# A change to a kernel

A Trainium2 kernel in raw Bass. Each change is traced through the code before it is run; then its result is given, and at the end why.

## The inputs

From the reference program:

~~~python
kernel_name = 'mk_gnn_resnorm_d4_gnn_r8_b9cd20'
~~~

The reference program's inputs, by name, type and shape:

~~~text
x: float32 [6250, 96]
src: int32 [106250]
dst: int32 [106250]
edge_attr_4: float32 [106250, 4]
edge_weight: float32 [106250]
L0_gnn_W1: float32 [96, 96]
L0_gnn_b1: float32 [96]
L0_gnn_W2: float32 [96, 96]
L0_gnn_b2: float32 [96]
L1_gnn_Wl1: float32 [96, 96]
L1_gnn_bl1: float32 [96]
L1_gnn_Wr1: float32 [96, 96]
L1_gnn_Wl2: float32 [96, 96]
L1_gnn_bl2: float32 [96]
L1_gnn_Wr2: float32 [96, 96]
L2_gnn_mlp_w: float32 [96, 192]
L2_gnn_mlp_b: float32 [96]
L3_gnn_W_node: float32 [96, 96]
L3_gnn_b_node: float32 [96]
L3_gnn_g_node: float32 [96]
L3_gnn_beta_node: float32 [96]
L3_gnn_W_edge: float32 [4, 96]
L3_gnn_b_edge: float32 [96]
L3_gnn_g_edge: float32 [96]
L3_gnn_beta_edge: float32 [96]
L3_gnn_W_msg: float32 [288, 96]
L3_gnn_b_msg: float32 [96]
L3_gnn_g_msg: float32 [96]
L3_gnn_beta_msg: float32 [96]
~~~

## The kernel

This version passes the check below. Parts that the changes do not touch are left out, as marked.

~~~python
import concourse.bass as bass
from concourse import mybir
from contextlib import ExitStack
def build(nc, x, pairs, weight_rows, edges, tails, mats_dram, rows_dram, bias_rows, cols, w_edge, out, N, E, F, FE):
    mats = list(mats_dram)
    fp32, bf16, fp16, i32 = mybir.dt.float32, mybir.dt.bfloat16, mybir.dt.float16, mybir.dt.int32
    ALU, ACT, AX = mybir.AluOpType, mybir.ActivationFunctionType, mybir.AxisListType
    P, U = 128, 8
    GE = P * U
    NG = -(-E // GE)
    NG += -NG % 4
    NT = NG * U
# ... lines 13 to 29 left out
    NV, NVT = 10, N // (10 * WN)
# ... lines 31 to 35 left out
    NBLK, GFIRST = 39, 80
    NODE0 = NBLK * BW
    NGATH = NG - GFIRST
    NTILE = NBLK * VW
    GT = GFIRST * U
    assert NODE0 <= N and NGATH > 0
    WBLK, WFIRST = 20, 40
# ... lines 43 to 45 left out
    assert WBLK % 2 == 0 and PB * 4 <= 1024 and NVW * NVT <= 512 and NODEW <= NODE0 and WFIRST <= GFIRST
    ctx = ExitStack()
    with ctx:
# ... lines 49 to 52 left out
        def sem(name):
            return ctx.enter_context(nc.semaphore(name))
# ... lines 55 to 64 left out
        idx_all = sb("idx_all", [P, NG, U], i32)
# ... lines 66 to 92 left out
        gather_base = sb("gather_base", [1, NG - GFIRST], i32)
# ... lines 94 to 269 left out
        with nc.Block() as block:
            @block.vector
            def _(eng):
# ... lines 273 to 324 left out
                link(nc.vector.tensor_scalar(gathB, grpB[:, GFIRST:NG], float(NODE0 - P), None, ALU.max))
# ... lines 326 to 336 left out
                link(nc.vector.tensor_reduce(top, ps23[0:1, 4, 0:GFIRST], AX.X, ALU.max))
# ... lines 338 to 401 left out
            def _(eng):
                eng.memset(dst_i[:, FT:NT], int(FAR)).then_inc(s_pad, 1)
                eng.memset(flat(idx_all[:, :, :])[:, FT:NT], 0).then_inc(s_pad, 1)
# ... lines 405 to 430 left out
                def fetch_runs(h, after):
                    eng.wait_ge(s_dve, after)
                    eng.sem_inc(loop_gate, 1)
                    for v in range(h * HV, (h + 1) * HV):
                        eng.indirect_dma_start(
                            out=runs_i[0:NVT, v * 2 * P:(v + 1) * 2 * P], out_offset=None, in_=pairs[:, :],
                            in_offset=bass.IndirectOffsetOnAxis(ap=start_i[0:NVT, v:v + 1], axis=0)).then_inc(s_fetch[h], 16)
# ... lines 438 to 443 left out
            def _(eng):
# ... lines 445 to 450 left out
                eng.dma_start(flat(idx_all[:, :, :])[:, 0:FT], edges["src"]).then_inc(s_src, 16)
                eng.dma_start(flat(idx_all[:, :, :])[0:RT, FT:FT + 1], tails["src"].rearrange("(p u) -> p u", u=1)).then_inc(s_src, 16)
# ... lines 453 to 463 left out
                    for u in range(UH):
                        o = (c * UH + u) * FE
                        eng.dma_start(wf[o:o + FE, u, :], w_edge).then_inc(s_w, 16)
                eng.wait_ge(s_w, 16 * (2 + len(mats) + len(BIAS_ROW) + len(cols) + PARTS * UH))
                eng.wait_ge(s_src, 32)
                eng.wait_ge(s_act, 18)
                eng.dma_start(ea6_dram[:, :], ea6.rearrange("p g c -> p (g c)")).then_inc(s_ea6, 16)
            @block.tensor
            def _(eng):
                eng.wait_ge(s_const, 7)
                eng.wait_ge(s_dve, step["groups"])
                nc.tensor.transpose(ps01[0:NG, 0, :], gmin, ident[:, :])
                nc.tensor.transpose(ps01[0:NG, 4, :], gmax, ident[:, :]).then_inc(s_pe, 1)
                eng.wait_ge(s_dve, step["spread"])
                nc.tensor.matmul(ps23[:, 0, 0:NG], spread_in[0:NG, 0, :], ident[0:NG, 0:NG], start=True, stop=True)
                nc.tensor.matmul(ps23[:, 4, 0:NG], spread_in[0:NG, 1, :], ident[0:NG, 0:NG], start=True, stop=True).then_inc(s_pe, 1)
                eng.wait_ge(s_bias, 16 * len(bias_rows))
                eng.wait_ge(s_mask, 4)
                nc.tensor.matmul(flat(ps45[:, 0:4, :])[:, 0:5 * F], ones_row[0:1, :], brow[0:1, 0:5, :].rearrange("a b f -> a (b f)"),
                                 start=True, stop=True).then_inc(s_pe, 1)
                for h in range(2):
                    for i, (name, source) in enumerate((("rel", run_c), ("src", run_d))):
                        eng.wait_ge(s_dve, step[name, h])
                        if i:
                            eng.wait_ge(s_bias, 16 * len(bias_rows) + 1)
                        for v in range(h * HV, (h + 1) * HV):
                            last = nc.tensor.transpose(bank_of(windows_ps[i], v), source[0:NVT, v * P:(v + 1) * P], ident[0:NVT, 0:NVT])
                        if h:
                            last.then_inc(s_pe, 1)
                eng.wait_ge(s_dve, step["cover"])
                for h in range(2):
                    last = nc.tensor.matmul(cover_ps, cover[0:NVT, h:h + 1], one_col[0:NVT, :], start=h == 0, stop=h == 1)
                last.then_inc(s_pe, 1)
                eng.wait_ge(s_dve, step["ok"])
                nc.tensor.matmul(ok_ps, ones_row[0:1, :], ok, start=True, stop=True).then_inc(s_pe, 1)
            @block.scalar
            def _(eng):
                eng.wait_ge(s_dve, step["first"])
                for v in range(NV):
                    if v:
                        eng.wait_ge(s_sign, v)
                    nc.scalar.activation(first_lt, first_f, ACT.Sign, bias=bound_lo[:, v:v + 1], scale=-1.0,
                                         accum_out=within[:, v:v + 1]).then_inc(s_sign, 1)
                eng.wait_ge(s_pad, 5)
                eng.wait_ge(s_ea, 32)
                for part, src4, after in ((0, ea_all, 0), (1, ea_rest, 1), (2, ea_rest, 2)):
                    if after:
                        eng.wait_ge(s_less, after)
                    for h in range(2):
                        nc.scalar.activation(ea_h[h][:, :, part, :], src4.rearrange("p g (h c) -> p g h c", h=2)[:, :, h, :],
                                             ACT.Copy).then_inc(s_act, 1)
                    eng.wait_ge(s_act, 2 * part + 2)
                for dest, part in ((3, 0), (4, 1), (5, 0)):
                    for h in range(2):
                        nc.scalar.activation(ea_h[h][:, :, dest, :], ea_h[h][:, :, part, :], ACT.Copy).then_inc(s_act, 2)
                eng.wait_ge(s_pe, 3)
                nc.scalar.activation(flat(bias_all[:, :, :]), flat(ps45[:, 0:4, :])[:, 0:5 * F], ACT.Copy).then_inc(s_bias, 1)
                eng.wait_ge(s_bias, 16 * len(bias_rows) + 1)
        def passes(eng):
            return eng.value_load(kcnt[0:1, 0:1], min_val=1, max_val=MAXW)
        def strays(eng):
            return eng.value_load(scnt[0:1, 0:1], min_val=1, max_val=MAXK * NG)
        def one_hot(eng, dest, g, offsets):
            return nc.vector.tensor_tensor(dest, offsets[:, :].unsqueeze(1).to_broadcast([P, U, P]),
                                           dstrel[:, bass.ds(g, 1), :].rearrange("p a u -> p (a u)").unsqueeze(2).to_broadcast([P, U, P]),
                                           ALU.is_equal)
        def start_pass(link):
            link(nc.vector.tensor_scalar(basek_i[0:1, :], base_run[0:1, :], float(NP), None, ALU.min))
        def end_pass(link):
            link(nc.vector.tensor_scalar(base_run[0:1, :], base_run[0:1, :], float(WIN), None, ALU.add))
            link(nc.vector.tensor_scalar(iotak[:, :], iotak[:, :], float(WIN), None, ALU.add))
        def start_phase(link, target):
            link(nc.vector.memset(target[:, :], 0.0))
            link(nc.vector.tensor_copy(iotak[:, :], iota0[:, :]))
            link(nc.vector.tensor_copy(base_run[0:1, :], base_row[0:1, :]))
            link.eng.sem_inc(loop_gate, 1)
        def accumulate(eng, target, g, ps):
            at = eng.value_load(basek_i[0:1, bass.ds(g, 1)], min_val=0, max_val=NP)
            return lambda: nc.vector.tensor_tensor(target[:, bass.ds(at, WIN)], target[:, bass.ds(at, WIN)], ps, ALU.add)
        keys_up, built, evac = sem("keys_up"), sem("built"), sem("evac")
        hot_up, counted, deg_rows, placed, sums_up, acc = sem("hot_up"), sem("counted"), sem("deg_rows"), sem("placed"), sem("sums_up"), sem("acc")
        blk_out = [sem(f"blk_out{i}") for i in range(3)]
        blk_in = [sem(f"blk_in{i}") for i in range(3)]
        got = [sem(f"got{i}") for i in range(3)]
        applied, zeroed, turned, turn_up, gathot_up = sem("applied"), sem("zeroed"), sem("turned"), sem("turn_up"), sem("gathot_up")
        deg_T, deg_up, deg_sd, deg_out = sem("deg_T"), sem("deg_up"), sem("deg_sd"), sem("deg_out")
        deg_in = sem("deg_in")
        rows_up, hi_up, rem_up, mid_up, parts_up = sem("rows_up"), sem("hi_up"), sem("rem_up"), sem("mid_up"), sem("parts_up")
        stored, parts_out = sem("stored"), sem("parts_out")
        keys_out, w_runs, ea_in = sem("keys_out"), sem("w_runs"), [sem(f"ea_in{i}") for i in range(2)]
        prod, prod_read, e_link = sem("prod"), sem("prod_read"), sem("e_link")
        centre, squared, sd_up = sem("centre"), sem("squared"), sem("sd_up")
        inv_link, s_back, s_rest = sem("inv_link"), sem("s_back"), sem("s_rest")
        rb_T, rb_x, rb_mm, rb_done, rb_link = sem("rb_T"), sem("rb_x"), sem("rb_mm"), sem("rb_done"), sem("rb_link")
        l_idx, l_hot, l_sum, l_acc, l_link = sem("l_idx"), sem("l_hot"), sem("l_sum"), sem("l_acc"), sem("l_link")
        ROUNDS = 5
        l_rows = [sem(f"l_rows{r}") for r in range(1, ROUNDS)]
        LAYER = {1: "L0W1", 2: "L0W2", 3: "L1Wl1T", 4: "L1Wl2T"}
        NODE_W = {3: "L1Wr1T", 4: "L1Wr2T"}
        NU = NBLK + NGATH
        spots = [(k + 1.2) * NBLK / (NGATH + 0.4) for k in range(NGATH)]
        spots[0:2] = [3.5, 4.5]
        order = sorted([(i + 1.0, 0, i) for i in range(NBLK)] + [(spots[k], 1, k) for k in range(NGATH)])
        UNITS = [(kind == 0, i) for _, kind, i in order]
        SPOT = [[p for p, (is_block, i) in enumerate(UNITS) if is_block == want] for want in (False, True)]
        def unit_at(r, p):
            return (r - 1) * NU + p
        def gather_end(kk):
            r, k = divmod(kk, NGATH)
            return r * NU + SPOT[0][k] + 1
        def block_end(m):
            r, i = divmod(m, NBLK)
            return r * NU + SPOT[1][i] + 1
        STRAY, RB_FIRST, RB_STEP = 4, 7, 2
        EARLY = NODE0 - P
        NEARLY = EARLY // CW
        EARLY_AT = {SPOT[1][-(-(c + 1) * CW // BW) - 1] + 3 + (c == 0) * 8: c for c in range(NEARLY)}
        assert max(EARLY_AT) < NU - 1 and min(EARLY_AT) >= RB_FIRST + RB_STEP * (NCH - 1) + 2 and len(EARLY_AT) == NEARLY
        STRAY_GATHER = sum(p <= STRAY + 1 for p in SPOT[0]) - 1
        PRE, AHEAD = 7, 6
        HOTS_AT = {}
        for k in range(1, NGATH):
            p = SPOT[0][k - 1] + 1
            assert UNITS[p][0] and p < SPOT[0][k]
            HOTS_AT[p] = k
        assert STRAY + 2 < RB_FIRST and 0 < STRAY_GATHER < NGATH
        rem3 = [work[i][:, 0:CB * F].rearrange("p (b f) -> p b f", f=F) for i in (0, 2)]
        PROW = U * 3 * F // 2
        gat_rows = [work_all[:, i * PROW:(i + 1) * PROW].bitcast(bf16).rearrange("p (u c) -> p u c", c=3 * F) for i in range(3)]
        l_rel = small[:, U:2 * U]
        l_ps = [ps6[0:F + 1, P:2 * P], ps7[0:F + 1, P:2 * P]]
        hot = work_all[:, 0:NP // 2].bitcast(bf16)
        HALF = -(-4 * CW // WN)
        row_ps = [ps01, ps23, ps45]
        degT_ps = ps45[:, 4, 0:NB]
        apply_ps = [flat(ps45[:, 0:4, :])[:, 0:3 * F], flat(ps45[:, 4:8, :])[:, 0:3 * F]]
        place_ps = [ps6[0:F + 1, 0:P], ps7[0:F + 1, 0:P]]
        turn_ps = ps67
        s1, v1 = [small[:, 16 + 8 * i:16 + 8 * i + CB] for i in range(2)], [small[:, 32 + 8 * i:32 + 8 * i + CB] for i in range(2)]
        def bc(ap):
            return ap.unsqueeze(2).to_broadcast([P, CB, F])
        def rows_of(r):
            return X if r in (3, 5) else TAB
        def rb_chunk(p, at):
            c, rest = divmod(p - at, RB_STEP)
            return c if rest == 0 and 0 <= c < NCH else None
        def unit_rows(n):
            return BW if UNITS[n % NU][0] else P
        def evac_of(t):
            g, k = divmod(t, VW)
            return g * EV + k // 4, k % 4
        with nc.Block() as block:
            @block.sync
            def _(eng):
                eng.wait_ge(l_acc, strays(eng) + 1)
                eng.dma_start(degrow.rearrange("(a b) p -> a (b p)", a=1), aggT[0:1, 0:NP]).then_inc(deg_out, 16)
                eng.wait_ge(deg_out, 16)
                eng.dma_start(deg_rows_sb, degrow).then_inc(deg_in, 16)
                def store_parts(n):
                    c = n % NCH
                    eng.wait_ge(parts_up, n + 1)
                    eng.dma_start(parts_dram[c * CW:(c + 1) * CW, :].rearrange("(b p) f -> p b f", p=P), Hs[:, c * CB:(c + 1) * CB, :]).then_inc(parts_out, 16)
                for c in range(NCH):
                    store_parts(c)
                eng.wait_ge(kw_link, 5)
                eng.dma_start(keys_dram[:, :], key_w[:, 0:NTW]).then_inc(keys_out, 16)
                eng.dma_start(slos_dram[:, :], slo_w[:, 0:NTW]).then_inc(keys_out, 16)
                for g in range(NBLK):
                    eng.wait_ge(evac, EV * (g + 1))
                    eng.dma_start(blocks_dram[g:g + 1, :, :].rearrange("a p c -> (a p) c"), flat(blk[g % 3])).then_inc(blk_out[g % 3], 16)
                for i in range(3):
                    eng.wait_ge(blk_out[i], 16 * ((NBLK - i + 2) // 3))
                def load(m):
                    g = m % NBLK
                    eng.wait_ge(applied, block_end(m - 3))
                    eng.dma_start(flat(blk[m % 3]), blocks_dram[g:g + 1, :, :].rearrange("a p c -> (a p) c")).then_inc(blk_in[m % 3], 16)
                for r in range(2, ROUNDS):
                    for g in range(3):
                        load((r - 1) * NBLK + g)
                    for c in range(NCH):
                        store_parts((r - 1) * NCH + c)
                    for g in range(3, NBLK):
                        load((r - 1) * NBLK + g)
                def store_table(c):
                    eng.wait_ge(rows_up, (ROUNDS - 1) * NCH + c + 1)
                    eng.dma_start(table[c * CW:(c + 1) * CW, :].rearrange("(b p) f -> p b f", p=P), X[:, c * CB:(c + 1) * CB, :]).then_inc(stored, 16)
                for c in range(NEARLY):
                    store_table(c)
                eng.wait_ge(applied, (ROUNDS - 1) * NU)
                eng.wait_ge(keys_out, 32)
                eng.dma_start(wkey, keys_dram[:, :]).then_inc(s_back, 16)
                eng.dma_start(wslo_h, slos_dram[:, :]).then_inc(s_back, 16)
                eng.dma_start(dst_w[:, 0:FT - WFIRST * U], edges["dst"][:, WFIRST * U:FT]).then_inc(s_back, 16)
                eng.dma_start(dst_w[0:RT, FT - WFIRST * U:FT + 1 - WFIRST * U], tails["dst"].rearrange("(p u) -> p u", u=1)).then_inc(s_back, 16)
                eng.wait_ge(zeroed, 8 + 2 * NCH)
                eng.dma_start(flat(ew_all)[:, 0:FT], edges["ew"]).then_inc(s_back, 16)
                eng.dma_start(flat(ew_all)[0:RT, FT:FT + 1], tails["ew"].rearrange("(p u) -> p u", u=1)).then_inc(s_back, 16)
                for i in range(2):
                    eng.dma_start(ea_ring[i].rearrange("p g c -> p (g c)"), ea6_dram[:, i * EPC * 2 * KE:(i + 1) * EPC * 2 * KE]).then_inc(ea_in[i], 16)
                for c in range(NEARLY, NCH):
                    store_table(c)
                eng.wait_ge(stored, 16 * NCH)
                eng.wait_ge(parts_out, 16 * NCH * (ROUNDS - 1))
            @block.gpsimd
            def _(eng):
                S = strays(eng)
                nc.gpsimd.memset(aggX[:, NP:AW], 0.0).then_inc(zeroed, 1)
                nc.gpsimd.memset(hot[:, N:NP], 0.0).then_inc(zeroed, 1)
                nc.gpsimd.memset(l_rows_sb[:, :, 0:F + 1], 1.0).then_inc(zeroed, 1)
                def rem(n):
                    c = n % NCH
                    r, b = n // NCH + 1, slice(c * CB, (c + 1) * CB)
                    eng.wait_ge(hi_up, n + 1)
                    if n >= 2:
                        eng.wait_ge(parts_up, n - 1)
                    nc.gpsimd.tensor_tensor(rem3[n % 2], rows_of(r)[:, b, :], Hs[:, b, 0:F], ALU.subtract).then_inc(rem_up, 1)
                def low(n):
                    c = n % NCH
                    b = slice(c * CB, (c + 1) * CB)
                    eng.wait_ge(mid_up, n + 1)
                    nc.gpsimd.tensor_tensor(Hs[:, b, 2 * F:3 * F], rem3[n % 2], Hs[:, b, F:2 * F], ALU.subtract).then_inc(parts_up, 1)
                def split_all(r):
                    for c in range(NCH):
                        if r > 1 and c >= NEARLY:
                            low(r * NCH + c - 1)
                            rem(r * NCH + c)
                        else:
                            rem(r * NCH + c)
                            if c:
                                low(r * NCH + c - 1)
                    low(r * NCH + NCH - 1)
                def gather(r, k):
                    kk = (r - 1) * NGATH + k
# ... lines 697 to 702 stand in the diff
                def stray_rows(r):
                    with eng.Fori(0, S) as i:
                        n = i + S * (r - 1)
                        eng.wait_ge(l_sum, n + S)
                        nc.gpsimd.tensor_copy(l_idx_sb[:, :], idx_all[:, bass.ds(i % NG, 1), :].rearrange("p a u -> p (a u)")).then_inc(l_idx, 1)
                        eng.wait_ge(l_idx, n + 1)
                        eng.sem_inc(loop_gate, 1)
                        for u in range(U):
                            eng.indirect_dma_start(
                                out=l_rows_sb[:, u, :], out_offset=None, in_=parts_dram[:, :],
                                in_offset=bass.IndirectOffsetOnAxis(ap=l_idx_sb[:, u:u + 1], axis=0)).then_inc(l_rows[r - 1], 16)
                eng.wait_ge(deg_T, 1)
                eng.wait_ge(deg_out, 16)
                nc.gpsimd.memset(aggT[:, NP:AW], 0.0).then_inc(zeroed, 1)
                split_all(0)
                for r in range(1, ROUNDS):
                    eng.wait_ge(parts_out, 16 * NCH * r)
                    for k in range(NGATH):
                        gather(r, k)
                        if k == STRAY_GATHER:
                            stray_rows(r)
                    if r < ROUNDS - 1:
                        eng.wait_ge(applied, r * NU)
                        split_all(r)
                eng.wait_ge(applied, (ROUNDS - 1) * NU)
                nc.gpsimd.memset(flat(ew_all)[:, FT:NT], 0.0).then_inc(zeroed, 1)
                eng.sem_inc(loop_gate, 1)
                for v in range(NVW):
                    eng.indirect_dma_start(
                        out=wruns[0:NVT, v * P:(v + 1) * P], out_offset=None, in_=weight_rows[:, :],
                        in_offset=bass.IndirectOffsetOnAxis(ap=start_i[0:NVT, v:v + 1], axis=0)).then_inc(w_runs, 16)
                eng.wait_ge(prod, (ROUNDS - 1) * NCH)
                nc.gpsimd.memset(aggT[:, :], 0.0).then_inc(zeroed, 1)
            @block.scalar
            def _(eng):
                def count_row(c):
                    eng.wait_ge(counted, c + 1)
                    nc.scalar.activation(aggX[:, c * CW:(c + 1) * CW].rearrange("p (h n) -> p h n", h=2),
                                         row_ps[c % 3][0:F + 1, :, :].rearrange("p (h b) n -> p h (b n)", h=2)[:, :, 0:CW // 2],
                                         ACT.Copy).then_inc(deg_rows, 1)
                def evacuate(q):
                    g, j = divmod(q, EV)
                    eng.wait_ge(built, g * VW + min(VW, 4 * j + 4))
                    if j == 0 and g >= 3:
                        eng.wait_ge(applied, block_end(g - 3))
                        eng.wait_ge(blk_out[g % 3], 16 * (g // 3))
                    two = psA[q % 2].rearrange("p (h c) n -> p h (c n)", h=2)[:, :, 0:2 * KW].rearrange("p h (b d) -> p h b d", d=2 * WN)
                    if 4 * j + 4 <= VW:
                        nc.scalar.activation(blk[g % 3][:, :, 4 * j * WN:(4 * j + 4) * WN].rearrange("p b (h d) -> p h b d", h=2), two,
                                             ACT.Copy).then_inc(evac, 1)
                    else:
                        nc.scalar.activation(blk[g % 3][:, :, 4 * j * WN:P], two[:, 0, :, 0:P - 4 * j * WN], ACT.Copy).then_inc(evac, 1)
                def hi(n):
                    c = n % NCH
                    b = slice(c * CB, (c + 1) * CB)
                    eng.wait_ge(rows_up, n + 1)
                    if c == 0 and n:
                        eng.wait_ge(applied, block_end(n // NCH * NBLK - 1))
                    nc.scalar.activation(Hs[:, b, 0:F], rows_of(n // NCH + 1)[:, b, :], ACT.Copy).then_inc(hi_up, 1)
                def mid(n):
                    c = n % NCH
                    b = slice(c * CB, (c + 1) * CB)
                    eng.wait_ge(rem_up, n + 1)
                    nc.scalar.activation(Hs[:, b, F:2 * F], rem3[n % 2], ACT.Copy).then_inc(mid_up, 1)
                def turn(n):
                    c = n % NCH
                    eng.wait_ge(turn_up, n + 1)
                    nc.scalar.activation(aggT[:, c * CW:(c + 1) * CW], flat(turn_ps[0:F, 0:CB, :]), ACT.Copy).then_inc(turned, 1)
                def node_T(r, c):
                    n = (r - 3) * NCH + c
                    eng.wait_ge(rb_T, n + 1)
                    eng.wait_ge(rb_mm, n)
                    nc.scalar.activation(xT[0:F, :], flat(ps01[0:F, 0:CB, :]), ACT.Copy).then_inc(rb_x, 1)
                def squares(r, c):
                    n = ((r - 2) // 2) * NCH + c
                    eng.wait_ge(centre, n + 1)
                    for j in range(CB):
                        last = nc.scalar.activation(sq_junk[:, j, :], tt3[c % 2][:, j, :], ACT.Square, bias=s1[c % 2][:, j:j + 1], accum_out=v1[c % 2][:, j:j + 1])
                    last.then_inc(squared, 1)
                def root(r, c):
                    n = ((r - 2) // 2) * NCH + c
                    eng.wait_ge(squared, n + 1)
                    nc.scalar.activation(v1[c % 2], v1[c % 2], ACT.Sqrt, bias=eps_col[:, 0:1], scale=1.0 / F).then_inc(sd_up, 1)
# ... lines 786 to 835 left out
            def _(eng):
# ... lines 837 to 852 left out
                def gather_hots(r, k):
                    kk = (r - 1) * NGATH + k
                    if kk >= 2:
                        eng.wait_ge(applied, gather_end(kk - 2))
                    nc.vector.tensor_tensor(gathot[kk % 2][:, :, :], iota_key[:, 0:P].unsqueeze(1).to_broadcast([P, U, P]),
# ... lines 858 to 864 left out
                def into_nodes(n):
# ... lines 866 to 873 left out
                    nc.vector.tensor_tensor(aggT[:, bass.ds(at, wide)], aggT[:, bass.ds(at, wide)], place_ps[n % 2][0:F, 0:wide], ALU.add).then_inc(acc, 1)
                def stray_sums(r, n_next):
# ... lines 876 to 881 left out
                    with eng.Fori(0, S) as i:
# ... lines 883 to 885 left out
                        link(nc.vector.tensor_scalar(l_rel, dstrel[:, bass.ds(g, 1), :].rearrange("p a u -> p (a u)"), ok_far[:, 0:1], None, ALU.add))
                        nc.vector.tensor_tensor(l_oh, iotak[:, :].unsqueeze(1).to_broadcast([P, U, P]),
                                                l_rel.unsqueeze(2).to_broadcast([P, U, P]), ALU.is_equal).then_inc(l_hot, 1)
                        at = eng.value_load(basek_i[0:1, bass.ds(g, 1)], min_val=0, max_val=NP)
                        eng.wait_ge(l_sum, n + 1)
                        rows_n = F if r else F + 1
                        nc.vector.tensor_tensor(aggX[0:rows_n, bass.ds(at, P)], aggX[0:rows_n, bass.ds(at, P)], l_ps[n_next % 2][0:rows_n, :], ALU.add).then_inc(l_acc, 1)
                        eng.wait_ge(l_acc, n + 2)
                        eng.wait_ge(l_hot, n + 1)
                        link(nc.vector.tensor_scalar(iotak[:, :], iotak[:, :], lastinc[:, bass.ds(g, 1)], None, ALU.add))
                        link(nc.vector.tensor_scalar(base_run[0:1, :], base_run[0:1, :], lastinc[0:1, bass.ds(g, 1)], None, ALU.add))
# ... lines 897 to 926 left out
                def first(r, c):
# ... lines 928 to 940 left out
                    elif r == 2:
# ... lines 942 to 950 left out
                    elif r != 1:
# ... lines 952 to 993 left out
                            eng.wait_ge(acc, n - 1)
                            stray_sums(r, n)
                        sums(n)
                        if p == 1:
                            eng.wait_ge(zeroed, {1: 4, 2: 5, 3: 6 + NCH, 4: 7 + 2 * NCH}[r])
                            if r < 3:
                                eng.wait_ge(turned, r * NCH)
                        if p:
                            into_nodes(n - 1)
                        if r in NODE_W:
                            c = rb_chunk(p, RB_FIRST + 2)
                            if c is not None:
                                node_sums(r, c)
                        if r > 1 and p - 1 in EARLY_AT:
                            first(r, EARLY_AT[p - 1])
                        if r in (2, 4) and p - 3 in EARLY_AT:
                            second_half(r, EARLY_AT[p - 3])
                    into_nodes(unit_at(r, NU - 1))
                    if r in (2, 4):
                        for p, c in EARLY_AT.items():
                            if p + 3 >= NU:
                                second_half(r, c)
                        first(r, NEARLY)
                        for c in range(NEARLY + 1, NCH):
                            first(r, c)
                            second_half(r, c - 1)
                        second_half(r, NCH - 1)
                    else:
                        for c in range(NEARLY if r > 1 else 0, NCH):
                            first(r, c)
                    if r < ROUNDS - 1:
                        eng.wait_ge(acc, r * NU)
                        nc.vector.memset(aggT[:, NP:AW], 0.0).then_inc(zeroed, 1)
            @block.tensor
            def _(eng):
                S = strays(eng)
                def build_block(t):
                    q, v = evac_of(t)
                    eng.wait_ge(keys_up, t + 1)
                    if v == 0 and q >= 2:
                        eng.wait_ge(evac, q - 1)
                    both = flat(psA[q % 2][:, 4 * (v // 2):4 * (v // 2) + 4, :])[:, 0:2 * KW].rearrange("p (b d) -> p b d", d=2 * WN)
                    nc.tensor.matmul(both[:, :, (v % 2) * WN:(v % 2 + 1) * WN], srchot[(t // 4) % 3][:, t % 4, :],
                                     keyhot[t % KEYS][:, 0:KW].rearrange("p (b d) -> p b d", d=WN), start=True, stop=True).then_inc(built, 1)
                def count(c):
                    eng.wait_ge(hot_up, 1 if c < 4 else 2)
                    if c >= 3:
                        eng.wait_ge(deg_rows, c - 2)
                    for h in range(2):
                        last = nc.tensor.matmul(flat(row_ps[c % 3][0:F + 1, 4 * h:4 * h + 4, :])[:, 0:CW // 2], ones_bf[:, :],
                                                hot[:, c * CW + h * CW // 2:c * CW + (h + 1) * CW // 2], start=True, stop=True)
                    last.then_inc(counted, 1)
                def place(n):
                    w = unit_rows(n)
                    eng.wait_ge(sums_up, n + 1)
                    if n >= 2:
                        eng.wait_ge(acc, n - 1)
                    nc.tensor.transpose(place_ps[n % 2][0:F, 0:w], R[n % 2][0:w, 0:F], ident[0:w, 0:w]).then_inc(placed, 1)
                def stray_products(r, n_next):
                    with eng.Fori(0, S) as i:
                        n = i + S * r
                        eng.wait_ge(l_hot, n + 1)
                        eng.wait_ge(l_acc, n + 1)
                        if r:
                            eng.wait_ge(l_rows[r - 1], i * (16 * U) + 16 * U)
                        for u in range(U):
                            if r == 0:
                                last = nc.tensor.matmul(l_ps[n_next % 2], l_rows_sb[:, u, 0:F + 1], l_oh[:, u, :], start=u == 0, stop=u == U - 1)
                            for part in range(3 if r else 0):
                                last = nc.tensor.matmul(l_ps[n_next % 2][0:F, :], l_rows_sb[:, u, part * F:(part + 1) * F], l_oh[:, u, :],
                                                        start=u == 0 and part == 0, stop=u == U - 1 and part == 2)
                        last.then_inc(l_sum, 1)
                def turn(n):
                    c = n % NCH
                    eng.wait_ge(rows_up, n + 1)
                    if c:
                        eng.wait_ge(turned, n)
                    for j in range(CB):
                        last = nc.tensor.transpose(turn_ps[0:F, j, :], TAB[:, c * CB + j, :], ident[:, :])
                    last.then_inc(turn_up, 1)
                def gathered_group(r, k, n):
                    kk = (r - 1) * NGATH + k
                    eng.wait_ge(gathot_up, kk + 1)
                    eng.wait_ge(got[kk % 3], 16 * U * (kk // 3 + 1))
                    for u in range(U):
                        last = nc.tensor.matmul(apply_ps[n % 2], gathot[kk % 2][:, u, :], gat_rows[kk % 3][:, u, :], start=u == 0, stop=u == U - 1)
                    last.then_inc(applied, 1)
                def node_T(r, c):
                    n = (r - 3) * NCH + c
                    node = X if r == 3 else TAB
                    if c == 0:
                        eng.wait_ge(prod_read, (r - 1) * NCH)
                    if n:
                        eng.wait_ge(rb_x, n)
                    for j in range(CB):
                        last = nc.tensor.transpose(ps01[0:F, j, :], node[:, c * CB + j, :], ident[:, :])
                    last.then_inc(rb_T, 1)
                def node_product(r, c):
                    n = (r - 3) * NCH + c
                    eng.wait_ge(rb_x, n + 1)
                    if n:
                        eng.wait_ge(rb_done, n)
                    for j in range(CB):
                        last = nc.tensor.matmul(ps23[:, j, 0:F], xT[0:F, j * P:(j + 1) * P], mat(NODE_W[r]), start=True, stop=True)
                    last.then_inc(rb_mm, 1)
                def product(r, c):
                    k = (r - 1) * NCH + c
                    if c >= 2:
                        eng.wait_ge(prod_read, k - 1)
                    elif r > 1:
                        eng.wait_ge(prod_read, (r - 1) * NCH)
                    if r == 1 and c == 0:
                        eng.wait_ge(deg_sd, 2)
                    for j in range(CB):
                        b = c * CB + j
                        out_ps = psA[c % 2][:, j, 0:F]
                        if r < 3:
                            last = nc.tensor.matmul(out_ps, aggX[:, b * P:(b + 1) * P], M[:, mats.index(LAYER[r]), :], start=True, stop=True)
                        else:
                            last = nc.tensor.matmul(out_ps, aggT[:, b * P:(b + 1) * P], mat(LAYER[r]), start=True, stop=True)
                    last.then_inc(prod, 1)
                eng.wait_ge(zeroed, 3)
                for c in range(NCH):
                    count(c)
                stray_products(0, 0)
                eng.wait_ge(deg_in, 16)
                nc.tensor.transpose(degT_ps, deg_rows_sb, ident[0:NB, 0:NB]).then_inc(deg_T, 1)
                for t in range(PRE):
                    build_block(t)
                for c in range(NCH):
                    turn(c)
                    for t in range((c + 1) * PRE, min(2 * VW, (c + 2) * PRE)):
                        build_block(t)
                for r in range(1, ROUNDS):
                    for p in range(NU):
                        n = unit_at(r, p)
                        is_block, i = UNITS[p]
                        if n >= 2:
                            eng.wait_ge(sums_up, n - 1)
                        if is_block:
                            m = (r - 1) * NBLK + i
                            if r == 1:
                                eng.wait_ge(evac, EV * (i + 1))
                                tiles = list(range((i + 2) * VW, (i + 3) * VW)) if i + 2 < NBLK else []
                            else:
                                eng.wait_ge(blk_in[m % 3], 16 * (m // 3 - (NBLK - m % 3 + 2) // 3 + 1))
                                tiles = []
                            for b in range(NB):
                                if p == 0 and b % CB == 0:
                                    c = b // CB
                                    if r == 2 and c == 0:
                                        turn(2 * NCH - 1)
                                    eng.wait_ge(parts_up, (r - 1) * NCH + c + 1)
                                if b % 2 == 0 and tiles:
                                    build_block(tiles.pop(0))
                                last = nc.tensor.matmul(apply_ps[n % 2], blk[m % 3][:, b, :], Hs[:, b, :], start=b == 0, stop=b == NB - 1)
                            last.then_inc(applied, 1)
                            assert not tiles
                        else:
                            gathered_group(r, i, n)
                        if p == 1 and r < 3:
                            eng.wait_ge(turned, r * NCH)
                        if p == STRAY + 1:
                            eng.wait_ge(acc, n - 1)
                            stray_products(r, n)
                        if p == STRAY + 2:
                            eng.wait_ge(l_acc, S * (r + 1) + 1)
# ... lines 1161 to 1182 left out
        NROW = 4
# ... lines 1184 to 1236 left out
        with nc.Block() as block:
            @block.gpsimd
            def _(eng):
                S = strays(eng)
                with eng.Fori(0, S) as i:
                    n = i + S * (ROUNDS - 1)
                    eng.wait_ge(l_sum, n + S)
                    nc.gpsimd.tensor_copy(l_idx_sb[:, :], idx_all[:, bass.ds(i % NG, 1), :].rearrange("p a u -> p (a u)")).then_inc(l_idx, 1)
                    eng.wait_ge(l_idx, n + 1)
                    eng.sem_inc(loop_gate, 1)
                    for u in range(U):
                        eng.indirect_dma_start(
                            out=wrows[NROW - 1][:, u, :], out_offset=None, in_=table[:, :],
                            in_offset=bass.IndirectOffsetOnAxis(ap=l_idx_sb[:, u:u + 1], axis=0)).then_inc(ws_rows, 16)
                for k in range(NWG):
                    if k >= NROW:
                        eng.wait_ge(summed, k - NROW + 1)
                    elif k == NROW - 1:
                        eng.wait_ge(l_sum, S * (ROUNDS + 1))
                    eng.sem_inc(loop_gate, 1)
                    for u in range(U):
                        eng.indirect_dma_start(
                            out=wrows[k % NROW][:, u, :], out_offset=None, in_=table[:, :],
                            in_offset=bass.IndirectOffsetOnAxis(ap=idx_all[:, WFIRST + k, u:u + 1], axis=0)).then_inc(gathered[k % NROW], 16)
# ... lines 1261 to 1310 left out
            def _(eng):
# ... lines 1312 to 1349 left out
                def stray_sums():
                    eng.sem_inc(loop_gate, 1)
                    with eng.Fori(0, S) as i:
# ... lines 1353 to 1355 left out
                        link(nc.vector.tensor_scalar(ws_rel, dstrel[:, bass.ds(g, 1), :].rearrange("p a u -> p (a u)"), ok_far[:, 0:1], None, ALU.add))
                        link(nc.vector.tensor_copy(ws_w, ew_all[:, bass.ds(g, 1), :].rearrange("p a u -> p (a u)")))
# ... lines 1358 to 1361 left out
                        at = eng.value_load(basek_i[0:1, bass.ds(g, 1)], min_val=0, max_val=NP)
                        eng.wait_ge(l_sum, n + 1)
                        eng.wait_ge(l_acc, n + 1)
                        nc.vector.tensor_tensor(aggT[:, bass.ds(at, P)], aggT[:, bass.ds(at, P)], sum_ps, ALU.add).then_inc(l_acc, 1)
                        link(nc.vector.tensor_scalar(iotak[:, :], iotak[:, :], lastinc[:, bass.ds(g, 1)], None, ALU.add))
                        link(nc.vector.tensor_scalar(base_run[0:1, :], base_run[0:1, :], lastinc[0:1, bass.ds(g, 1)], None, ALU.add))
# ... lines 1368 to 1370 left out
                def into_nodes(k, dense):
# ... lines 1372 to 1377 left out
                    nc.vector.tensor_tensor(aggT[:, bass.ds(at, WIN)], aggT[:, bass.ds(at, WIN)], sum_ps[:, 0:WIN], ALU.add).then_inc(acc_done, 1)
# ... lines 1379 to 1585 left out
        with nc.Block() as block:
            @block.scalar
            def _(eng):
                edge_constants("scalar", eng)
                def load(c, r):
                    eng.wait_ge(p_T, c + 1)
                    eng.sem_inc(loop_gate, 1)
                    nc.scalar.activation(nodes[r], X[:, bass.ds(c * CB, CB), :], ACT.Copy).then_inc(p_in, 1)
# ... lines 1594 to 1596 left out
                def source_operands(c):
                    eng.wait_ge(p_pmm, c + 1)
                    eng.sem_inc(loop_gate, 1)
                    nc.scalar.activation(TAB[:, bass.ds(c * CB, CB), :], ps23[:, 0:CB, 0:F], ACT.Copy).then_inc(p_p, 1)
                def node_features(c):
                    eng.wait_ge(p_mm, c + 3)
                    eng.sem_inc(loop_gate, 1)
                    nc.scalar.activation(rT[:, bass.ds(c * CW, 4 * P)], ps6[0:F, :], ACT.Relu, bias=cvec("b_node"))
                    nc.scalar.activation(rT[:, bass.ds(c * CW + 4 * P, CW - 4 * P)], ps7[0:F, 0:CW - 4 * P], ACT.Relu,
# ... lines 1606 to 1684 left out
            def _(eng):
# ... lines 1686 to 1688 left out
                def store(c, r):
                    eng.wait_ge(p_split, c + 1)
                    eng.dma_start(qtable[bass.ds(c * CW, CW), :].rearrange("(b p) f -> p b f", p=P), qst3[r]).then_inc(m_q[r], 16)
                    eng.wait_ge(p_p, c + 2)
                    eng.dma_start(table[bass.ds(c * CW, CW), :].rearrange("(b p) f -> p b f", p=P),
                                  TAB[:, bass.ds(c * CB, CB), :]).then_inc(p_tab, 16)
# ... lines 1695 to 1719 left out
        with nc.Block() as block:
            @block.gpsimd
            def _(eng):
                K = passes(eng)
                with eng.Fori(0, K) as k:
                    for g in range(NG):
                        eng.wait_ge(q["hs"], k * NG + max(g - 1, 2))
                        eng.sem_inc(loop_gate, 1)
                        for u in range(U):
                            eng.indirect_dma_start(
                                out=rows[g % NROW][:, u, :], out_offset=None, in_=table[:, :],
                                in_offset=bass.IndirectOffsetOnAxis(ap=idx_all[:, g, u:u + 1], axis=0)).then_inc(gathered[g % NROW], 16)
            @block.sync
            def _(eng):
# ... lines 1734 to 1736 left out
                with eng.Fori(0, K) as k:
                    eng.wait_ge(q_pass, k + 1)
                    eng.sem_inc(loop_gate, 1)
                    for g in range(NG):
                        at = eng.value_load(basek_i[0:1, g:g + 1], min_val=0, max_val=NP)
                        eng.wait_ge(q["pre"], k * NG + g + 1)
                        eng.dma_start(qwin[g % 2][0:WIN, :], qtable[bass.ds(at, WIN), :]).then_inc(q_win[g % 2], 16)
# ... lines 1744 to 1920 left out
        with nc.Block() as block:
            @block.scalar
            def _(eng):
                batch_stddev(eng, 0, 2)
                def load(c, r):
                    eng.wait_ge(f_T, c + 1)
                    eng.sem_inc(loop_gate, 1)
                    nc.scalar.activation(part[r][0], aggT[:, bass.ds(c * CW, CW)], ACT.Copy)
                    nc.scalar.activation(part[r][1], spare[0:F + 2, bass.ds(c * CW, CW)], ACT.Copy).then_inc(f_in, 1)
# ... lines 1930 to 1937 left out
            def _(eng):
# ... lines 1939 to 1952 left out
                def first(c, r, base):
# ... lines 1954 to 1956 left out
                    link(nc.vector.tensor_tensor(ttf[r], psA[r][:, 0:CB, 0:F], X[:, bass.ds(c * CB, CB), :], ALU.add))
# ... lines 1958 to 1992 left out
            def _(eng):
                eng.sem_inc(f_free, 2)
                def store(c, r):
                    eng.wait_ge(f_out, c + 3)
                    eng.dma_start(out[bass.ds(c * CW, CW), :].rearrange("(b p) f -> p b f", p=P), ot[r]).then_inc(f_dma, 16)
# ... lines 1998 to 2010 left out
def kernel(**inputs):
# ... lines 2012 to 2041 left out
    pairs = given("pairs", np.stack([a["src"], a["dst"]], axis=1))
# ... lines 2043 to 2049 left out
~~~

## The check

Each version is built for the chip and then run in the instruction-level simulator with its race detector on. The run must end, and the outputs must be finite and agree with the reference within bounds. A version can fail by a data race, a semaphore race, a deadlock, NaN or inf, wrong values, a read of memory that it has not written, or a refusal by the build. The simulator fills memory that was never written with NaN and refuses most reads of bytes that still belong to an earlier tile.

## Change 1, to the kernel above

~~~diff
--- before.py
+++ after.py
@@ -697,6 +697,10 @@
                     if kk >= 3:
                         eng.wait_ge(applied, gather_end(kk - 3))
                     for u in range(U):
+                        if u >= 2:
+                            eng.wait_ge(got[kk % 3], 16 * (U * (kk // 3) + u - 1))
+                        elif k:
+                            eng.wait_ge(got[(kk - 1) % 3], 16 * (U * ((kk - 1) // 3) + U - 1 + u))
                         eng.indirect_dma_start(
                             out=gat_rows[kk % 3][:, u, :], out_offset=None, in_=parts_dram[:, :],
                             in_offset=bass.IndirectOffsetOnAxis(ap=idx_all[:, GFIRST + k, u:u + 1], axis=0)).then_inc(got[kk % 3], 16)
~~~

### Trace

1. The diff has one hunk, in `gather(r, k)` on gpsimd, inside `for u in range(U)` before each `indirect_dma_start`.
   - For `u >= 2` it adds a wait on `got[kk % 3]` for `16 * (U * (kk // 3) + u - 1)`.
   - For `u` of 0 or 1 with `k` nonzero it adds a wait on `got[(kk - 1) % 3]` for `16 * (U * ((kk - 1) // 3) + U - 1 + u)`.
   - No buffer, shape, index, bank or increment changes. The semaphores are `got[0..2]`, and the rows still go to `gat_rows[kk % 3]`.

2. Can the new waits hang? U is 8. Take kk = 0, k = 0.
   - u = 0 and u = 1 issue with no new wait. u = 2 waits `got[0] >= 16` with 32 units of increments issued. u = 3 waits 32 with 48 issued. u = 7 waits 96 with 112 issued.
   - Take kk = 1. u = 0 waits `got[0] >= 112` and u = 1 waits 128, and gather 0 issued 8 * 16 = 128. u = 2 waits `got[1] >= 16`.
   - Take kk = 3, the second use of slot 0. u = 0 waits `got[2] >= 112` and u = 1 waits `got[2] >= 128`. u = 2 waits `got[0] >= 16 * (8 + 1) = 144`, with 128 + 32 = 160 issued.
   - Every threshold is at most what the same queue has already issued, and those DMAs need nothing further from gpsimd. This closes with no deadlock.

3. Does a round boundary break the counts? `kk = (r - 1) * NGATH + k` runs on without a gap, and each gather adds 128 to its slot. At k = 0 of a later round the `elif k` branch is skipped. The last gather of the old round was consumed before `eng.wait_ge(applied, r * NU)` let gpsimd go on to `split_all(r)`. For the last round, where no split follows, k = 0 still comes after the previous round's split. `stray_rows` uses `l_rows[r - 1]`, not `got`, so it adds nothing to these counts. The arithmetic holds.

4. Which increments can meet the new waits? At kk = 0, u = 2, DMA 0 and DMA 1 are both in flight, and both carry `.then_inc(got[kk % 3], 16)`. Nothing orders the second after the first, since u = 1 has no wait at k = 0.
   - The wait asks for 16 of a possible 32. DMA 0 alone can supply it, DMA 1 alone can, or a mix of engine completions from both can.
   - The Trainium skill's page "DMA: Bandwidth & Descriptors" says that a DMA's semaphore increment is made of +1 posts from engines that finish independently. It warns that a threshold can pass before an earlier DMA has landed when two in flight share a semaphore. It also says that sharing a queue does not order two DMAs.
   - Is that closed by an earlier wait? The only line before it is `eng.wait_ge(applied, gather_end(kk - 3))`, which applies at kk >= 3 and covers older gathers. It does not order DMA 0 against DMA 1.

5. Middle trip: kk = 4, u = 5. The wait is `got[1] >= 16 * (8 + 4) = 192`. Issued is 128 + 5 * 16 = 208. DMA 3 and DMA 4 can both be outstanding, so either may provide the last 16. The wait for u = 0 of the next gather asks for 7 of the 8 completions, with the same ambiguity. Only the u = 1 wait (8 of 8) is unambiguous. The pattern occurs in every gather of every round.

6. Does the ambiguity damage data? Tensor reads `gat_rows[kk % 3]` only after `eng.wait_ge(got[kk % 3], 16 * U * (kk // 3 + 1))`, the full total with nothing further issued on that slot. Reuse of the slot waits on `applied`. The eight DMAs write disjoint `u` slices. So no stale row is read, and values and memory order stay intact. The hazard is on the semaphore alone.

7. Do the printed waits elsewhere tolerate partial counts? The printed DMA waits ask for full totals: `parts_out` at `16 * NCH * r`, `keys_out` at 32, `l_rows` at `i * (16 * U) + 16 * U`, and `blk_in` per slot with reuse behind `applied`. None is a precedent for passing with k - 1 of k unordered completions. Whether the detector treats one Pool queue as completing in order is not shown by the code, and the chip description says it does not.

8. Weighing: no deadlock, no data race and no wrong value follow. The first fault is the wait at kk = 0, u = 2, which increments of two concurrent DMAs can meet on any schedule. The check names that as a semaphore race. The remaining chance of a pass lies in the wait protecting no data. The forecast is a semaphore race at the first gather.

Verdict before the run: it fails with a semaphore race (chance of passing: 24 in 100).

### Result

The version failed with a semaphore race.

~~~text
SemaphoreRace: Pool (I-1023) waits for semaphore $136 got0 >= 16, which can be met by Pool (I-1017) (incremented it to 16) and also by Pool (I-1020) (incremented it to 32): on hardware the wait may pass after either.
~~~

## Trying a fix

Step 4 found this fault: at kk = 0, u = 2 the wait `got0 >= 16` is Pool (I-1023), and I-1017 and I-1020 are the unordered DMAs of u = 0 and 1. Keeping two in flight requires a semaphore for each parity of `u`.

~~~diff
--- before.py
+++ after.py
@@ -545,5 +545,5 @@
         blk_out = [sem(f"blk_out{i}") for i in range(3)]
         blk_in = [sem(f"blk_in{i}") for i in range(3)]
-        got = [sem(f"got{i}") for i in range(3)]
+        got = [sem(f"got{i}") for i in range(2)]
         applied, zeroed, turned, turn_up, gathot_up = sem("applied"), sem("zeroed"), sem("turned"), sem("turn_up"), sem("gathot_up")
         deg_T, deg_up, deg_sd, deg_out = sem("deg_T"), sem("deg_up"), sem("deg_sd"), sem("deg_out")
@@ -698,11 +698,9 @@
                         eng.wait_ge(applied, gather_end(kk - 3))
                     for u in range(U):
-                        if u >= 2:
-                            eng.wait_ge(got[kk % 3], 16 * (U * (kk // 3) + u - 1))
-                        elif k:
-                            eng.wait_ge(got[(kk - 1) % 3], 16 * (U * ((kk - 1) // 3) + U - 1 + u))
+                        if kk or u >= 2:
+                            eng.wait_ge(got[u % 2], 16 * (U // 2 * kk + u // 2))
                         eng.indirect_dma_start(
                             out=gat_rows[kk % 3][:, u, :], out_offset=None, in_=parts_dram[:, :],
-                            in_offset=bass.IndirectOffsetOnAxis(ap=idx_all[:, GFIRST + k, u:u + 1], axis=0)).then_inc(got[kk % 3], 16)
+                            in_offset=bass.IndirectOffsetOnAxis(ap=idx_all[:, GFIRST + k, u:u + 1], axis=0)).then_inc(got[u % 2], 16)
                 def stray_rows(r):
                     with eng.Fori(0, S) as i:
@@ -1079,5 +1077,6 @@
                     kk = (r - 1) * NGATH + k
                     eng.wait_ge(gathot_up, kk + 1)
-                    eng.wait_ge(got[kk % 3], 16 * U * (kk // 3 + 1))
+                    for i in range(2):
+                        eng.wait_ge(got[i], 16 * (U // 2) * (kk + 1))
                     for u in range(U):
                         last = nc.tensor.matmul(apply_ps[n % 2], gathot[kk % 2][:, u, :], gat_rows[kk % 3][:, u, :], start=u == 0, stop=u == U - 1)
~~~

Each gather DMA now waits for every earlier one of its parity, so each semaphore has one DMA in flight and two overlap. Tensor waits for 64 * (kk + 1) on both; later increments follow the counted ones through the Pool waits, so they do not race. Every threshold is already issued, so no deadlock arises. The risks are a left-out use of `got` and the higher semaphore totals; both look small. Chance of passing: 86 in 100.

The patched version passed the check.

The pass confirms that with `got[u % 2]` no wait is met by two unordered increments. The patch was not run on a chip. It cures the fault and keeps the change's depth of two gather DMAs. It gives up the semaphore per row slot, which the tensor wait on both parities replaces. "Every threshold is already issued" is true of the Pool waits only: tensor's wait for `16 * (U // 2) * (kk + 1)` may come before Pool issues that gather. "Requires a semaphore for each parity of `u`" is too strong: where a wait asks for only the older of the two DMAs in flight, the two need separate semaphores, and the parity of `u` is one way to give them these.

## Why change 1 failed

The rule that decides: among the completion increments of DMAs, one that a wait does not count must be ordered after the wait or after the increments that it does count. The ground is the skill's DMA page, as step 4 reports it. Before the change, in the printed code, only tensor waited on `got`, for the full total of a slot, and the wait on `applied` held back the slot's next increments.

On a chip (not run) only the pacing could slip. Tensor reads `gat_rows` after the full `16 * U * (kk // 3 + 1)`, the `u` slices are disjoint, and reuse waits on `applied`, so by the code no data is harmed.

The trace in hindsight. The forecast was right, and step 4 decided it.

One side remark in step 4 is false: "The only line before it is `eng.wait_ge(applied, gather_end(kk - 3))`". At kk = 0 that line is not executed, and `eng.wait_ge(parts_out, 16 * NCH * r)` stands before the gather; neither orders u = 0 against u = 1, so the conclusion stands.

The counts in steps 2 and 5 recount correctly (112, 128, 144 of 160, 192 of 208). Step 6 rightly finds the data safe. Step 7's open doubt, whether the detector takes the Pool queue as completing in order, is settled by the message: it does not.

To carry over. When a change paces DMAs with waits on their completion semaphore, look for increments of that semaphore that the threshold does not count: if one of them is ordered neither after the wait nor after the counted increments, different increments can meet the wait, even where it guards no data.
